# A change to a kernel

A Trainium2 kernel in raw Bass. Each change is traced through the code before it is run; then its result is given, and at the end why.

## The inputs

From the reference program:

~~~python
kernel_name = 'mk_hybrid_d2_jaxref_r8_2f9783'
~~~

The reference program's inputs, by name, type and shape:

~~~text
L0_attn_a_x: float32 [4, 512, 128]
L0_attn_a_w_qkv: float32 [128, 384]
L0_attn_a_w_proj: float32 [128, 128]
L0_attn_a_q_gamma: float32 [8]
L0_attn_a_q_beta: float32 [8]
L0_attn_a_k_gamma: float32 [8]
L0_attn_a_k_beta: float32 [8]
L0_attn_b_W_dq: float32 [128, 32]
L0_attn_b_W_uq: float32 [32, 128]
L0_attn_b_W_dkv: float32 [128, 32]
L0_attn_b_W_uk: float32 [32, 128]
L0_attn_b_W_uv: float32 [32, 128]
L0_attn_b_W_o: float32 [128, 128]
L0_ffn_Wqkv: float32 [6, 128, 3072]
L0_ffn_q_scale: float32 [6, 64]
L0_ffn_k_scale: float32 [6, 64]
L0_ffn_Wo: float32 [6, 1024, 128]
L0_ffn_ln_g: float32 [6, 128]
L0_ffn_ln_b: float32 [6, 128]
L0_ffn_W1: float32 [6, 128, 682]
L0_ffn_b1: float32 [6, 682]
L0_ffn_W2: float32 [6, 341, 128]
L0_ffn_b2: float32 [6, 128]
L1_attn_a_w_qkv: float32 [128, 384]
L1_attn_a_proj_matrix: float32 [16, 8, 32]
L1_attn_a_w_out: float32 [128, 128]
L1_attn_a_b_out: float32 [128]
L1_attn_b_w_qkv: float32 [3, 16, 8, 128]
L1_attn_b_w_o: float32 [128, 128]
L1_ffn_w_gate: int32 [384, 128]
L1_ffn_w_up: int32 [384, 128]
L1_ffn_w_down: int32 [128, 384]
~~~

## The kernel

This version passes the check below. Parts that the changes do not touch are left out, as marked.

~~~python
import numpy as np
from contextlib import ExitStack
import concourse.bass as bass
from concourse import mybir
from concourse.alu_op_type import AluOpType as ALU
F32 = mybir.dt.float32
BF16 = mybir.dt.bfloat16
I32 = mybir.dt.int32
ACT = mybir.ActivationFunctionType
AX = mybir.AxisListType
P = 128
BATCH, SEQ = 4, 512
TOK = BATCH * SEQ
EPS = 1e-5
DEPTH, HEADS, HD, WIN = 6, 16, 64, 32
INNER = HEADS * HD
QKV = 3 * INNER
FF = int(P * 4 * 2 / 3)
FF_ROWS = [min(P, FF - P * j) for j in range(3)]
TB = SEQ // P
KEYS = 2 * WIN
NEG = -1e30
SH, SD = 16, 8
SG = SH // 4
NORM_SCALE = 2.0 ** 16
AHEAD = 80
class Events:
    def __init__(self, sem, counted, name):
        self.sem, self.counted, self.name = sem, counted, name
        self.start = counted.get(name, 0)
    def at(self, n):
        return n + self.start
    def past(self, n):
        self.start += n
        self.counted[self.name] = self.counted.get(self.name, 0) + n
    def leave(self, n):
        self.counted[self.name] = self.counted.get(self.name, 0) + n
class Counts:
    def __init__(self, eng, turn, per_turn):
        self.eng, self.turn, self.per_turn, self.bases, self.ahead = eng, turn, per_turn, {}, 0
    def next(self):
        after = Counts(self.eng, self.turn, self.per_turn)
        after.bases, after.ahead = self.bases, self.ahead + 1
        return after
    def wait(self, e, n):
        k = self.per_turn[e]
        if k not in self.bases:
            base = self.turn * k
            self.bases[k] = base if isinstance(base, int) else self.eng.snap(base)
        self.eng.wait_ge(e.sem, self.bases[k] + (e.start + n + self.ahead * k))
# ... lines 51 to 83 left out
class Core:
    def __init__(self, nc, ctx, d):
# ... lines 86 to 94 left out
        self.ps = ctx.enter_context(nc.psum_tensor("ps", [P, 8, 512], F32))
        self.sems, self.counted = {}, {}
        self.arena = -(-nc.sbuf_base // 32) * 32
    def sb(self, ctx, name, shape, dt=F32):
        self.names += 1
        return ctx.enter_context(self.nc.sbuf_tensor(f"{name}_{self.names}", shape, dt))
    def events(self, *names):
        for n in names:
            if n not in self.sems:
                self.sems[n] = self.ctx.enter_context(self.nc.semaphore(n))
        got = [Events(self.sems[n], self.counted, n) for n in names]
        return got[0] if len(got) == 1 else got
    def region(self, start, size):
        at = [start]
        def place(name, shape, dt=F32):
            bytes_ = int(np.prod(shape[1:])) * (2 if dt == BF16 else 4)
            self.names += 1
            tile = self.nc.alloc_sbuf_tensor_at(f"{name}_{self.names}", shape, dt, offset=self.arena + at[0])
            at[0] += -(-bytes_ // 32) * 32
            assert at[0] <= start + size, (name, at[0] - start - size)
            return tile
        return place
EARLY, LATE = (0, 68160), (68160, 126976)
class Stage:
    def __init__(self, sync, gpsimd, tensor, scalar, vector):
        self.programs = {"sync": sync, "gpsimd": gpsimd, "tensor": tensor, "scalar": scalar, "vector": vector}
def weave(eng, name, stages, joins):
    now, taken = stages[0].programs[name](eng), 0
    for after, (start, pace) in zip(stages[1:], joins):
        for _ in range(start - taken):
            next(now)
        then, taken = after.programs[name](eng), 0
        for _ in now:
            for _ in range(pace):
                next(then)
                taken += 1
        now = then
    for _ in now:
        pass
def run(core, stages, joins=()):
    with core.nc.Block() as block:
        block.sync(lambda eng: weave(eng, "sync", stages, joins))
        block.gpsimd(lambda eng: weave(eng, "gpsimd", stages, joins))
        block.tensor(lambda eng: weave(eng, "tensor", stages, joins))
        block.scalar(lambda eng: weave(eng, "scalar", stages, joins))
        block.vector(lambda eng: weave(eng, "vector", stages, joins))
EPS_COL, LN_UP_COL = 0, 1
# ... lines 142 to 148 left out
        def _(sp):
            sp.dma_start(core.ident[:, :], d["identity"]).then_inc(loaded_id.sem, 16)
            sp.dma_start(xt[:, :, :], d["L0_attn_a_x"].rearrange("b (t p) c -> p (b t) c", p=P)).then_inc(loaded.sem, 16)
        @block.gpsimd
        def _(pool):
            pool.memset(core.mean_w[:, :], 1.0 / P).then_inc(made.sem, 1)
            pool.memset(core.small[:, EPS_COL:EPS_COL + 1], EPS).then_inc(made.sem, 1)
            pool.memset(core.small[:, LN_UP_COL:LN_UP_COL + 1], float(8.0 * np.log(2.0))).then_inc(made.sem, 1)
        @block.tensor
        def _(pe):
            pe.wait_ge(loaded_id.sem, 16)
            pe.wait_ge(loaded.sem, 16)
            for k in range(TOK // P):
                bank = k // 4 % 4
                last = pe.transpose(core.ps[:, bank, k % 4 * P:k % 4 * P + P], xt[:, k, :], core.ident[:, :])
                if k % 4 == 3:
                    last.then_inc(turned.sem, 1)
        @block.vector
        def _(dve):
            dve.wait_ge(loaded_id.sem, 16)
            dve.tensor_copy(core.ident16[:, :], core.ident[:, :])
            for b in range(BATCH):
                dve.wait_ge(turned.sem, b + 1)
                dve.tensor_copy(core.x[:, b * SEQ:(b + 1) * SEQ], core.ps[:, b, :]).then_inc(moved.sem, 1)
# ... lines 173 to 179 left out
        def _(pe):
            for k in range(TOK // P):
                last = pe.transpose(core.ps[:, k // 4, k % 4 * P:k % 4 * P + P], core.x[:, k * P:k * P + P], core.ident[:, :])
                if k % 4 == 3:
                    last.then_inc(turned.sem, 1)
        @block.vector
        def _(dve):
            for b in range(BATCH):
                dve.wait_ge(turned.sem, b + 1)
                dve.tensor_copy(yt[:, b * TB:b * TB + TB, :], core.ps[:, b, :].rearrange("p (t c) -> p t c", t=TB)).then_inc(moved.sem, 1)
        @block.sync
        def _(sp):
            for b in range(BATCH):
                sp.wait_ge(moved.sem, b + 1)
                sp.dma_start(d["out"][b].rearrange("(t p) c -> p t c", p=P), yt[:, b * TB:b * TB + TB, :]).then_inc(stored.sem, 16)
            sp.wait_ge(stored.sem, 16 * BATCH)
# ... lines 196 to 206 left out
        def _(pe):
            for b in range(BATCH):
                if add_z:
                    pe.wait_ge(added.sem, added.at(b + 1))
                pe.matmul(ps[:, b, :], core.mean_w[:, :], x[:, cols[b]], start=True, stop=True).then_inc(mean.sem, 1)
            for b in range(BATCH):
                pe.wait_ge(squared.sem, squared.at(b + 1))
                pe.matmul(ps[:, 4 + b, :], core.mean_w[:, :], q[:, cols[b]], start=True, stop=True).then_inc(var.sem, 1)
        @block.vector
        def _(dve):
            if add_z:
                for b in range(BATCH):
                    dve.tensor_tensor(x[:, cols[b]], x[:, cols[b]], z[:, cols[b]], ALU.add).then_inc(added.sem, 1)
            for b in range(BATCH):
                if add_z:
                    dve.wait_ge(added.sem, added.at(b + 1))
                dve.wait_ge(mean.sem, mean.at(b + 1))
                dve.tensor_tensor(c[:, cols[b]], x[:, cols[b]], ps[:, b, :], ALU.subtract).then_inc(centred.sem, 1)
            for b in range(BATCH):
                dve.wait_ge(rstd.sem, rstd.at(b + 1))
                dve.tensor_tensor(z[:, cols[b]], c[:, cols[b]], r[:, cols[b]], ALU.mult).then_inc(done.sem, 1)
        @block.scalar
        def _(act):
            act.preload_act_table_set("natural_log_exp_and_others")
            for b in range(BATCH):
                act.wait_ge(centred.sem, centred.at(b + 1))
                act.activation(q[:, cols[b]], c[:, cols[b]], ACT.Square).then_inc(squared.sem, 1)
            for b in range(BATCH):
                act.wait_ge(var.sem, var.at(b + 1))
                act.activation(r[:, cols[b]], ps[:, 4 + b, :], ACT.Ln, bias=core.small[:, EPS_COL:EPS_COL + 1]).then_inc(ln.sem, 1)
            for b in range(BATCH):
                act.wait_ge(ln.sem, ln.at(b + 1))
                act.activation(r[:, cols[b]], r[:, cols[b]], ACT.Exp, scale=-0.5).then_inc(rstd.sem, 1)
# ... lines 240 to 243 left out
def add_z_to_x(core):
    nc, x, z = core.nc, core.x, core.z
    with nc.Block() as block:
        @block.vector
        def _(dve):
            dve.tensor_tensor(x[:, :], x[:, :], z[:, :], ALU.add)
STEPS_A_TURN = 2 * TB
TURNS = DEPTH * BATCH
STEPS = TURNS * STEPS_A_TURN
WINDOWS = SEQ // WIN
FF_AT = [P * j for j in range(3)]
PRE = 18
LN_AT = {0: -17, 1: -14, 2: -11, 3: 4}
def local_block(core, attention):
# ... lines 258 to 263 left out
    sq_done, q_kept, ln_done, inv_done, exp_done, v_kept, band_set = ev("sq_done", "q_kept", "ln_done", "inv_done", "exp_done", "v_kept", "band_set")
# ... lines 265 to 274 left out
    LAG_TR, LAG_S, LAG_PN, LAG_AV = 1, 2, 3, 4
    N_STEPS = STEPS + 12
    PJ, TQ, TK, SB, VP, PO, FB = ps[:, 0:2, :], ps[:, 2, :], ps[:, 3, :], ps[:, 4, :], ps[:, 5, :], ps[:, 6, :], ps[:, 7, :]
    FF_LOADS_A_LAYER = 3
    def item(k, lag):
        m = k - lag
        return m if 0 <= m < STEPS else None
    def row_of(turn):
        return slice(turn % BATCH * SEQ, turn % BATCH * SEQ + SEQ)
    def ff_turn(k, at):
        turn, s = divmod(k - at, STEPS_A_TURN)
        return turn - 1 if s == 0 and 0 <= turn - 1 < TURNS else None
    early, late = core.region(*EARLY), core.region(*LATE)
# ... lines 288 to 324 left out
    def ln_batch(k, lag):
        return next((b for b, at in LN_AT.items() if at == k - lag), None)
    def ln_bank(b):
        return ps[:, attention.row_bank if b < 3 else 7, :]
    def ln_tiles(b):
        return (sq[:, 0, :], sq[:, 1, :], sq[:, 1, :]) if b < 3 else (fc[:, :], fq[:, :], fq[:, :])
    def cols_of(b):
        return slice(b * SEQ, b * SEQ + SEQ)
    def sync(sp):
        def load_ff(l):
            w2d = d["L0_ffn_W2"][l]
            sp.dma_start(w1[:, l % 2, :], d["L0_ffn_W1"][l]).then_inc(ld_ff[l % 2].sem, 16)
            sp.dma_start(w2[:, l % 2, 0:2, :], w2d[0:2 * P, :].rearrange("(k p) c -> p k c", p=P)).then_inc(ld_ff[l % 2].sem, 16)
            sp.dma_start(w2[0:FF_ROWS[2], l % 2, 2, :], w2d[2 * P:FF, :]).then_inc(ld_ff[l % 2].sem, 16)
        def load_wq(l):
            sp.dma_start(wq[l % 2][:, :], d["L0_ffn_Wqkv"][l, :, 0:2 * INNER]).then_inc(ld_wq[l % 2].sem, 16)
        def load_wvo(l):
            sp.dma_start(wvo[l % 2][:, :, :], core.wvo[l].rearrange("p (j c) -> p j c", j=4)).then_inc(ld_wvo[l % 2].sem, 16)
        for k in range(-PRE, N_STEPS):
# ... lines 344 to 348 left out
                for s, name in enumerate(("L0_ffn_q_scale", "L0_ffn_k_scale")):
                    by_half = d[name].rearrange("l (e c) -> l e c", e=2)
                    for e in range(2):
                        half = by_half[:, e, :][None, :, :].to_broadcast([P, DEPTH, HD // 2])
                        sp.dma_start(scales[:, :, 0, s, e, :], half).then_inc(ld_tables.sem, 16)
                        sp.dma_start(scales[:, :, 1, s, 1 - e, :], half).then_inc(ld_tables.sem, 16)
                sp.dma_start(bandf[:, :, :], d["band"].rearrange("p (v c) -> p v c", v=2)).then_inc(ld_tables.sem, 16)
                load_wvo(0)
            if k == 0:
                attention.all_free(sp)
                load_ff(0)
                for col, name in enumerate(("L0_ffn_ln_g", "L0_ffn_ln_b", "L0_ffn_b2")):
                    sp.dma_start(ffc[:, col, :], d[name].rearrange("l p -> p l"), allow_slow_non_contiguous=True).then_inc(ld_ffc.sem, 16)
                for half in range(2):
                    for j in range(3):
                        at = half * FF + FF_AT[j]
                        sp.dma_start(ffc[0:FF_ROWS[j], 3 + 3 * half + j, :], d["L0_ffn_b1"][:, at:at + FF_ROWS[j]].rearrange("l p -> p l"), allow_slow_non_contiguous=True).then_inc(ld_ffc.sem, 16)
            l, s = divmod(k - 2, BATCH * STEPS_A_TURN)
            l += 1
            if s == 0 and 1 <= l < DEPTH:
                if l >= 2:
                    sp.wait_ge(pj_ready.sem, pj_ready.at((l - 1) * BATCH * STEPS_A_TURN))
                load_wq(l)
                if l >= 2:
                    sp.wait_ge(vp_ready.sem, vp_ready.at((l - 1) * BATCH * WINDOWS))
                load_wvo(l)
            if s == 12 and 1 <= l < DEPTH:
                if l >= 2:
                    sp.wait_ge(w2_ready.sem, w2_ready.at((l - 1) * BATCH))
                load_ff(l)
            yield
    def gpsimd(pool):
        def shifted_row(turn):
            par = turn % 2
            col = turn % BATCH * SEQ
            pool.tensor_copy(xs[0:64, par, :], z[0:64, col:col + SEQ])
            pool.tensor_copy(xs[64:P, par, 1:SEQ], z[64:P, col:col + SEQ - 1]).then_inc(xs_done.sem, 1)
        for k in range(-PRE, N_STEPS):
            if k == -PRE:
                attention.early_free(pool)
                pool.memset(xs[:, :, 0:1], 0.0).then_inc(cleared.sem, 1)
                pool.wait_ge(cleared.sem, cleared.at(1))
            if (b := ln_batch(k, 4)) is not None and b < 2:
                pool.wait_ge(l_z.sem, l_z.at(b + 1))
                shifted_row(b)
                pool.wait_ge(xs_done.sem, xs_done.at(b + 1))
            if k == 0:
                attention.all_free(pool)
                pool.memset(kt[:, :, 0:WIN], 0.0).then_inc(cleared.sem, 1)
                pool.memset(fs[:, 0:1], 0.0).then_inc(cleared.sem, 1)
                pool.wait_ge(cleared.sem, cleared.at(3))
            m = item(k, LAG_TR)
            if m is not None:
                pool.wait_ge(rope_done.sem, rope_done.at(m + 1))
                pool.tensor_tensor(ra[:, m % 2, :, :], ra[:, m % 2, :, :], rb[:, :, :], ALU.add).then_inc(sum_done.sem, 1)
            if (a := ff_turn(k, 4)) is not None:
                pool.wait_ge(z_attn.sem, z_attn.at(a + 1))
# ... lines 406 to 420 left out
            if s == 2 and 2 <= turn + 1 < TURNS:
                if turn + 1 >= BATCH:
                    pool.wait_ge(z_ffn.sem, z_ffn.at(turn + 2 - BATCH))
                else:
                    pool.wait_ge(l_z.sem, l_z.at(turn + 2))
                pool.wait_ge(pj_ready.sem, pj_ready.at(turn * STEPS_A_TURN))
                pool.wait_ge(vp_ready.sem, vp_ready.at(turn * WINDOWS))
                pool.wait_ge(qkr_done.sem, qkr_done.at(k - LAG_TR + 1))
# ... lines 429 to 437 left out
    def tensor(pe):
        def values(n):
            turn, v = divmod(n, WINDOWS)
            l = turn // BATCH
            if n % (BATCH * WINDOWS) == 0:
                pe.wait_ge(ld_wvo[l % 2].sem, ld_wvo[l % 2].at(16 * (l // 2 + 1)))
            if n:
                pe.wait_ge(v_kept.sem, v_kept.at(n))
            for j in range(4):
                last = pe.matmul(VP[32 * j:32 * j + 32, :], xs[:, turn % 2, v * WIN:v * WIN + WIN], wvo[l % 2][:, j, :], start=True, stop=True)
            last.then_inc(vp_ready.sem, 1)
        def gate(a, j):
            l = a // BATCH
            at = FF + FF_AT[j]
            pe.matmul(FB[0:FF_ROWS[j], :], w1[:, l % 2, at:at + FF_ROWS[j]], fh[:, :], start=True, stop=True).then_inc(gate_ready.sem, 1)
        def value(a, j):
            l = a // BATCH
            at = FF_AT[j]
            pe.matmul(FB[0:FF_ROWS[j], :], w1[:, l % 2, at:at + FF_ROWS[j]], fh[:, :], start=True, stop=True).then_inc(value_ready.sem, 1)
        for k in range(-PRE, N_STEPS):
            if (b := ln_batch(k, 0)) is not None:
                attention.row_free(pe)
                attention.x_final(pe, b)
                if 1 <= b < 3:
                    pe.wait_ge(l_ln.sem, l_ln.at(b))
                pe.matmul(ln_bank(b), core.mean_w[:, :], x[:, cols_of(b)], start=True, stop=True).then_inc(l_mean.sem, 1)
            if (b := ln_batch(k, 1)) is not None:
                pe.wait_ge(l_squared.sem, l_squared.at(b + 1))
                pe.matmul(ln_bank(b), core.mean_w[:, :], ln_tiles(b)[1], start=True, stop=True).then_inc(l_var.sem, 1)
            if k == 0:
                attention.all_free(pe)
                pe.wait_ge(cleared.sem, cleared.at(3))
            if (a := ff_turn(k, 9)) is not None:
                pe.wait_ge(gate_kept.sem, gate_kept.at(3 * a + 2))
                gate(a, 2)
            if (a := ff_turn(k, 10)) is not None:
                pe.wait_ge(fm_done.sem, fm_done.at(3 * a + 1))
                value(a, 1)
            m = item(k, 0)
            if m is not None:
# ... lines 478 to 521 left out
                pe.matmul(FB, core.mean_w[:, :], fs[:, :], start=True, stop=True).then_inc(mean_ready.sem, 1)
            m = item(k, LAG_AV)
            if m is not None:
                turn, s = divmod(m, STEPS_A_TURN)
                t, up = divmod(s, 2)
                pe.wait_ge(pturned.sem, pturned.at(m + 1))
                pe.wait_ge(v_kept.sem, v_kept.at(turn * WINDOWS + 4 * t + 4))
                if s == 0 and turn:
                    pe.wait_ge(z_kept.sem, z_kept.at(turn))
                for i in range(2):
                    for half in (1, 0):
                        for w in range(TB):
                            v = TB * t + w - 1 + half
                            if v < 0:
                                continue
                            last = pe.matmul(PO[32 * w:32 * w + 32, t * P:t * P + P], pt[:, m % 2, i * TB + w, half, :], vs[:, v, 2 * up + i, :],
                                             start=up == 0 and i == 0 and half == 1, stop=up == 1 and i == 1 and half == 0, skip_group_check=True)
                last.then_inc(av_ready.sem, 1)
            if (a := ff_turn(k, 7)) is not None:
# ... lines 541 to 588 left out
    def scalar(act):
        def keep_values(n):
            turn, v = divmod(n, WINDOWS)
            act.wait_ge(vp_ready.sem, vp_ready.at(n + 1))
            if turn:
                last_use = min(2 * ((v + 1) // TB) + 1, STEPS_A_TURN - 1)
                act.wait_ge(av_ready.sem, av_ready.at((turn - 1) * STEPS_A_TURN + last_use + 1))
            act.activation(vs[:, v, :, :].rearrange("p u c -> p (u c)"), VP, ACT.Copy).then_inc(v_kept.sem, 1)
        def keep_gate(a, j):
            rows = FF_ROWS[j]
            l = a // BATCH
            act.wait_ge(bias_done.sem, bias_done.at(2 * l + 2))
            act.wait_ge(gate_ready.sem, gate_ready.at(3 * a + j + 1))
            act.activation(graw[0:rows, j, :], FB[0:rows, :], ACT.Identity, bias=ffb[0:rows, l % 2, 1, j:j + 1]).then_inc(gate_kept.sem, 1)
        for k in range(-PRE, N_STEPS):
            if (b := ln_batch(k, 0)) is not None:
                act.wait_ge(l_centred.sem, l_centred.at(b + 1))
                act.activation(ln_tiles(b)[1], ln_tiles(b)[0], ACT.Square).then_inc(l_squared.sem, 1)
            if (b := ln_batch(k, 1)) is not None:
                act.wait_ge(l_var.sem, l_var.at(b + 1))
                act.activation(ln_tiles(b)[2], ln_bank(b), ACT.Ln, bias=core.small[:, EPS_COL:EPS_COL + 1]).then_inc(l_ln.sem, 1)
                act.wait_ge(l_ln.sem, l_ln.at(b + 1))
                act.activation(ln_tiles(b)[2], ln_tiles(b)[2], ACT.Exp, scale=-0.5).then_inc(l_rstd.sem, 1)
            if k == 0:
                attention.all_free(act)
            m = item(k, 0)
            if m is not None:
                act.wait_ge(pj_ready.sem, pj_ready.at(m + 1))
                if m:
                    act.wait_ge(ss_done.sem, ss_done.at(m))
                act.activation(sq[:, :, :], PJ, ACT.Square).then_inc(sq_done.sem, 1)
            if (a := ff_turn(k, 6)) is not None:
                act.wait_ge(var_ready.sem, var_ready.at(a + 1))
                act.activation(fq[:, :], FB, ACT.Ln, bias=core.small[:, EPS_COL:EPS_COL + 1]).then_inc(fln_done.sem, 1)
# ... lines 623 to 633 left out
            if (a := ff_turn(k, 3)) is not None:
                act.wait_ge(av_ready.sem, av_ready.at((a + 1) * STEPS_A_TURN))
                if a:
                    act.wait_ge(zt_ready.sem, zt_ready.at(a))
                act.activation(zt[:, :], PO, ACT.Copy).then_inc(z_kept.sem, 1)
            m = item(k, LAG_S)
            if m is not None:
# ... lines 641 to 643 left out
                for n in range(8):
                    last = act.activation(pr[:, m % 2, n, :], SB[:, n * KEYS:n * KEYS + KEYS], ACT.Exp, bias=neg[:, m % 2, n:n + 1])
                last.then_inc(exp_done.sem, 1)
            before = m
            m = item(k, LAG_TR)
# ... lines 649 to 651 left out
            if before is not None and before + 1 < STEPS:
                kind = 0 if (before + 1) % STEPS_A_TURN < 2 else 1
                act.wait_ge(exp_done.sem, exp_done.at(before + 1))
                act.activation(SB.rearrange("p (i c) -> p i c", i=2), bandf[:, kind, None, :].to_broadcast([P, 2, TB * KEYS]), ACT.Copy).then_inc(band_set.sem, 1)
            m = item(k, 0)
# ... lines 657 to 675 left out
    def vector(dve):
        def tables(l):
            for kind in range(2):
                dve.tensor_tensor(rope[l % 2][:, kind, :, :], base[:, kind, :, :],
                                  scales[:, l, kind, :, :, :].rearrange("p s e c -> p (s e c)")[:, None, :].to_broadcast([P, TB, 2 * HD]), ALU.mult).then_inc(tables_done.sem, 1)
        def product(a, j):
            rows, l = FF_ROWS[j], a // BATCH
            dve.wait_ge(value_ready.sem, value_ready.at(3 * a + j + 1))
            dve.wait_ge(gelu_done.sem, gelu_done.at(a + 1))
            dve.scalar_tensor_tensor(fm[0:rows, j, :], FB[0:rows, :], ffb[0:rows, l % 2, 0, j:j + 1], gl[0:rows, j, :], ALU.add, ALU.mult).then_inc(fm_done.sem, 1)
        for k in range(-PRE, N_STEPS):
# ... lines 687 to 692 left out
                dve.tensor_tensor(ln_tiles(b)[0], x[:, cols_of(b)], ln_bank(b), ALU.subtract).then_inc(l_centred.sem, 1)
            if (b := ln_batch(k, 2)) is not None:
                dve.wait_ge(l_rstd.sem, l_rstd.at(b + 1))
                dve.tensor_tensor(z[:, cols_of(b)], ln_tiles(b)[0], ln_tiles(b)[2], ALU.mult).then_inc(l_z.sem, 1)
            if k == -6:
                dve.wait_ge(ld_tables.sem, ld_tables.at(16 * 11))
                dve.tensor_copy(band[:, :], bandf[:, 0, :]).then_inc(tables_done.sem, 1)
                tables(0)
            if k == 0:
                attention.all_free(dve)
            m = item(k, LAG_S)
            if m is not None:
                dve.wait_ge(s_ready.sem, s_ready.at(m + 1))
                dve.tensor_reduce(neg[:, m % 2, :], SB.rearrange("p (n c) -> p n c", c=KEYS), AX.X, ALU.max, negate=True).then_inc(max_done.sem, 1)
            m = item(k, LAG_PN)
            if m is not None:
                dve.wait_ge(den_done.sem, den_done.at(m + 1))
                if m >= 2:
                    dve.wait_ge(pn_done.sem, pn_done.at(m - 1))
# ... lines 712 to 768 left out
            if m is not None:
                dve.wait_ge(exp_done.sem, exp_done.at(m + 1))
                dve.tensor_reduce(den[:, m % 2, :], pr[:, m % 2, :, :], AX.X, ALU.add).then_inc(den_done.sem, 1)
            m = item(k, LAG_PN)
# ... lines 773 to 802 left out
    for par in range(2):
        ld_wq[par].leave(16 * DEPTH // 2)
        ld_wvo[par].leave(16 * DEPTH // 2)
        ld_ff[par].leave(16 * FF_LOADS_A_LAYER * DEPTH // 2)
    def early_free(eng):
        eng.wait_ge(vp_ready.sem, vp_ready.at(TURNS * WINDOWS))
        eng.wait_ge(rope_done.sem, rope_done.at(STEPS))
        eng.wait_ge(ss_done.sem, ss_done.at(STEPS))
        eng.wait_ge(band_set.sem, band_set.at(STEPS - 1))
    def turns_free(eng):
        eng.wait_ge(tk_ready.sem, tk_ready.at(STEPS))
    def attention_free(eng):
        eng.wait_ge(av_ready.sem, av_ready.at(STEPS))
    def z_final(eng, b):
        eng.wait_ge(z_ffn.sem, z_ffn.at(TURNS - BATCH + b + 1))
    stage = Stage(sync, gpsimd, tensor, scalar, vector)
    stage.early_free, stage.turns_free, stage.attention_free, stage.z_final = early_free, turns_free, attention_free, z_final
    return stage
def swiglu(core, first):
    nc, d, x, z, ps = core.nc, core.d, core.x, core.z, core.ps
    ld_w, floated, scaled, turned, kept = core.events("sw_ld", "sw_floated", "sw_scaled", "sw_turned", "sw_kept")
    gate_mm, up_mm, y_mm, silu_done, h_done, added = core.events("sw_gate", "sw_up", "sw_y", "sw_silu", "sw_h", "sw_added")
    T = 3
    per_turn = {gate_mm: T, up_mm: T, silu_done: T, h_done: T, y_mm: 1, added: 1}
    if first:
        size = 3 * T * P * 4
        core.sw = core.region(sum(LATE) - size, size)("sw", [P, 3, T, P])
    w = core.sw
    if first:
        with ExitStack() as ctx:
            wi = core.sb(ctx, "wi", [P, 3, T, P], I32)
            wf = core.sb(ctx, "wf", [P, 3, T, P])
            block = ctx.enter_context(nc.Block())
            @block.sync
            def _(sp):
                sp.dma_start(wi[:, 0, :, :], d["L1_ffn_w_gate"].rearrange("(t p) c -> p t c", p=P)).then_inc(ld_w.sem, 16)
                sp.dma_start(wi[:, 1, :, :], d["L1_ffn_w_up"].rearrange("(t p) c -> p t c", p=P)).then_inc(ld_w.sem, 16)
                sp.dma_start(wi[:, 2, :, :], d["L1_ffn_w_down"].rearrange("p (t c) -> p t c", c=P)).then_inc(ld_w.sem, 16)
            @block.vector
            def _(dve):
                dve.wait_ge(ld_w.sem, 48)
                dve.tensor_copy(wf[:, :, :, :], wi[:, :, :, :]).then_inc(floated.sem, 1)
                dve.wait_ge(floated.sem, 1)
                dve.tensor_scalar(wf[:, :, :, :], wf[:, :, :, :], float(np.float32(1.0 / 127.0)), None, ALU.mult).then_inc(scaled.sem, 1)
                for k in range(3):
                    dve.wait_ge(turned.sem, k + 1)
                    dve.tensor_copy(w[:, k, :, :], ps[:, k, 0:T * P].rearrange("p (t c) -> p t c", t=T)).then_inc(kept.sem, 1)
            @block.tensor
            def _(pe):
                pe.wait_ge(scaled.sem, 1)
                for k in range(3):
                    for t in range(T):
                        last = pe.transpose(ps[:, k, t * P:t * P + P], wf[:, k, t, :], core.ident[:, :])
                    last.then_inc(turned.sem, 1)
# ... lines 857 to 880 left out
        def _(act):
            act.sem_inc(silu_done.sem, AHEAD)
            act.preload_act_table(ACT.Silu)
            with act.Fori(0, BATCH) as b:
                turn = Counts(act, b, per_turn)
                for t in range(T):
                    turn.wait(gate_mm, t + 1)
                    turn.wait(h_done, t + 1 - T)
                    act.activation(sg[:, t, :], ps[:, t, :], ACT.Silu).then_inc(silu_done.sem, 1)
# ... lines 890 to 905 left out
PARTS = 3
STACK = PARTS * PARTS * SD
M_ROW = STACK
TWO_ONES = float(np.array([0x3F803F80], np.uint32).view(np.float32)[0])
def load_output_weights(core, sp, wp, w, sem):
    rows = w.rearrange("(g j c) m -> j c g m", g=SG, j=4)
    for j in range(4):
        sp.dma_start(wp[32 * j:32 * j + SD, :, :], rows[j]).then_inc(sem, 16)
ROW_ITEMS = BATCH * SH
ROW_GROUPS = BATCH * SG
def small_attention(core, kind, local=None):
# ... lines 917 to 931 left out
    NP = len(q_pieces)
    if kind == "latent":
        Q_BANKS, K_BANKS, AV_BANK, MISC_BANK, ROW_BANK = (1, 2, 3), (4, 5), 6, 7, 0
    else:
        Q_BANKS, K_BANKS, AV_BANK, MISC_BANK, ROW_BANK = (0, 1, 2), (3, 4), 5, 6, 7
    LAG = 7
    RING = 8
    TURN_VW, MAKE_VW = -25, -24
    AV_AT = {1: (0,), 2: (1,), 3: (2, 3)}
    FIRST, LAST = -SH - 11, ROW_ITEMS + LAG + 10
# ... lines 942 to 944 left out
    s_mm, mt_mm, st_mm, av_mm, sum_mm, y_mm = ev("sa_s_mm", "sa_mt_mm", "sa_st_mm", "sa_av_mm", "sa_sum_mm", "sa_y_mm")
    squared, row_ln, row_rstd, latent_kept, q_kept, k_kept, qk_squared, qk_ln, qk_rstd = ev(
        "n_squared", "n_ln", "n_rstd", "sa_latent_kept", "sa_q_kept", "sa_k_kept", "sa_qk_squared", "sa_qk_ln", "sa_qk_rstd")
    exp_done, out_kept, ln_done, recip_done = ev("sa_exp_done", "sa_out_kept", "sa_ln_done", "sa_recip_done")
    x_summed, centred, row_done, v_kept, max_done, mcut_done, out_normed, added = ev(
        "n_added", "n_centred", "n_done", "sa_v_kept", "sa_max_done", "sa_mcut_done", "sa_out_normed", "sa_added")
    qk_normed, qk_ready, cut_done = ev("sa_qk_normed", "sa_qk_ready", "sa_cut_done")
    cut_stored, ld_low, ld_high, *ld_m = ev("sa_cut_stored", "sa_ld_low", "sa_ld_high", "sa_ld_m_even", "sa_ld_m_odd")
    vw_turned, vw_made, vw_kept_act, vw_kept_dve, vw_out_act, vw_out_dve = ev(
        "vw_turned", "vw_made", "vw_kept_act", "vw_kept_dve", "vw_out_act", "vw_out_dve")
    ld_vw = ev(*(f"vw_ld_{l}" for l in range(DEPTH)))
    vw_stored = ev("vw_stored_even", "vw_stored_odd")
    loads = 2 * PARTS
    SLOT = PARTS * SD
    STACK_AT = (7, 9, 11)
    pieces = nc.dram_tensor(f"{kind}_pieces", (BATCH, PARTS, 2, P, SEQ), BF16, kind="Internal").ap()
    if kind == "norm":
        core.wvo = nc.dram_tensor("wvo_scratch", (DEPTH, P, 4 * 4 * P), F32, kind="Internal").ap()
    def layer_at(k, at):
        l, s = divmod(k - at, 2)
        return l if kind == "norm" and s == 0 and 0 <= l < DEPTH else None
    def batch_at(k, at):
        b, s = divmod(k - at, SH)
        return b + 1 if s == 0 and 0 <= b + 1 < BATCH else None
    def group_at(k, at):
        g, s = divmod(k - LAG - at, 4)
        return g if s == 0 and 0 <= g < ROW_GROUPS else None
    def head_at(k, lag):
        return k - lag if 0 <= k - lag < ROW_ITEMS else None
    def cols_of(b):
        return slice(b * SEQ, b * SEQ + SEQ)
    early, late = core.region(*EARLY), core.region(*LATE)
# ... lines 977 to 984 left out
    lat = early("lat", [32, 2, 2, SEQ]) if kind == "latent" else None
    cmask = early("cmask", [P, P], BF16)
    nm = early("nm", [P, 2, 4, TB])
    mf = early("mf", [4 * TB, P])
    m1 = early("m1", [4 * TB, P])
    gb = early("gb", [P, 4])
    va = late("va", [P, 2, TB, SH, 32])
    qs1, ks1 = late("qs", [P, SH, SEQ], BF16), late("ks", [P, SH, SEQ], BF16)
    pt = late("pt", [P, RING, width])
    rr = late("rr", [P, 2, SEQ])
    on = late("on", [P, SG, SEQ])
    rest = early if kind == "norm" else late
    mcut = rest("mcut", [4 * TB, 2, PARTS, P], BF16)
    sums = rest("sums", [P, P])
    wp = rest("wp", [P, SG, P])
    ou = rest("ou", [P, 2, SEQ])
    qs, ks = (qs0, qs1), (ks0, ks1)
    if kind == "norm":
        wv = [pt[:, 2 + l, 0:INNER] for l in range(DEPTH)]
        wo = [pt[:, 2 + l, INNER:2 * INNER].rearrange("p (k c) -> p k c", c=P) for l in range(DEPTH)]
        wvo = [pt[:, i, :].rearrange("p (j c) -> p j c", j=4) for i in range(2)]
# ... lines 1006 to 1014 left out
    if kind != "latent":
        with nc.Block() as block:
            @block.gpsimd
            def _(pool):
                pool.memset(wp[:, :, :], 0.0).then_inc(prep_pool.sem, 1)
                pool.memset(tmp[:, 3, :], 0.0).then_inc(prep_pool.sem, 1)
                pool.memset(va[:, :, :, :, :], 0.0).then_inc(prep_pool.sem, 1)
                pool.wait_ge(prep_pool.sem, prep_pool.at(3))
                pool.memset(va[:, :, :, :, SD:SD + 1], 1.0).then_inc(prep_pool.sem, 1)
# ... lines 1024 to 1043 left out
            def _(dve):
                dve.wait_ge(ld_w.sem, ld_w.at(16 * n_ld))
                if kind == "norm":
# ... lines 1047 to 1051 left out
                    dve.tensor_tensor(by_channel(w[:, 0:2, :]), by_head(tmp[:, 0:2, :]),
                                      mean[:, :, :, None].to_broadcast([P, 2, SH, SD]), ALU.subtract).then_inc(prep_dve.sem, 1)
                    dve.tensor_copy(w[:, 2, :], tmp[:, 2, :])
                    dve.tensor_scalar(gb[:, 0:2], gb[:, 0:2], scale, None, ALU.mult).then_inc(prep_dve.sem, 1)
# ... lines 1056 to 1069 left out
                def _(pe):
                    pe.wait_ge(ld_w.sem, ld_w.at(16 * n_ld))
                    for s in range(3):
                        last = pe.transpose(ps[:, 0, s * P:s * P + P], tmp[:, s, :], core.ident[:, :])
                    last.then_inc(prep_pe.sem, 1)
                    for g in range(SG):
                        pe.wait_ge(prep_dve.sem, prep_dve.at(2 + g))
                        pe.transpose(ps[:, 1, g * P:g * P + P], tmp[:, 3, :], core.ident[:, :]).then_inc(prep_pe.sem, 1)
    def sync(sp):
        def store_cut(b, p):
            sp.wait_ge(cut_done.sem, cut_done.at(5 * b + 2 * p + 1))
            sp.dma_start(pieces[b, p].rearrange("s r t -> r s t"), cut[:, p, :, :]).then_inc(cut_stored.sem, 16)
        def stack(b, s, p, heads, done):
            rows = (qs, ks)[s][b % 2][SLOT * p:SLOT * p + SLOT, heads, :]
            if s == 0:
                of_part = pieces[b, p, 0].rearrange("(c h) t -> c h t", c=SD)[:, heads, :].rearrange("c h t -> c (h t)")
                sp.dma_start(rows, of_part[:, None, :].to_broadcast([SD, PARTS, rows.shape[1] * SEQ])).then_inc(done.sem, 16)
            else:
                all_parts = pieces[b, :, 1].rearrange("e (c h) t -> c e h t", c=SD)[:, :, heads, :].rearrange("c e h t -> c e (h t)")
                sp.dma_start(rows, all_parts).then_inc(done.sem, 16)
        def maxima(g):
            b, gb_ = divmod(g, SG)
            sp.wait_ge(mcut_done.sem, mcut_done.at(6 * g + 6))
            for c in range(PARTS):
                sp.dma_start(qs[b % 2][M_ROW + c:M_ROW + c + 1, 4 * gb_:4 * gb_ + 4, :].rearrange("o h (i t) -> o (h i) t", i=TB), mcut[:, g % 2, c, :]).then_inc(ld_m[g % 2].sem, 16)
        for k in range(FIRST, LAST):
# ... lines 1096 to 1109 left out
            if (b := batch_at(k, 1)) is not None:
                for p in range(PARTS):
                    store_cut(b, p)
                if b == 0:
                    sp.wait_ge(ones_set.sem, ones_set.at(1))
                    sp.wait_ge(cut_stored.sem, cut_stored.at(16 * PARTS))
                    for heads, done in ((slice(0, SH // 2), ld_low), (slice(SH // 2, SH), ld_high)):
                        for p in range(PARTS):
                            stack(b, 0, p, heads, done)
                            stack(b, 1, p, heads, done)
            for p, at in enumerate(STACK_AT):
                if (b := batch_at(k, at)) is not None and b >= 1:
                    if p == 0:
                        sp.wait_ge(cut_stored.sem, cut_stored.at(16 * PARTS * (b + 1)))
                        if b == 1:
                            sp.wait_ge(ones_set.sem, ones_set.at(2))
                        if b >= 2:
                            sp.wait_ge(st_mm.sem, st_mm.at(NP * SH * (b - 1)))
                    stack(b, 0, p, slice(0, SH), ld_low)
                    stack(b, 1, p, slice(0, SH), ld_low)
            yield
    def gpsimd(pool):
        def set_ones(par):
            rows = ks[par][:, :, :].rearrange("r h t -> r (h t)").bitcast(F32)
            pool.memset(rows, TWO_ONES).then_inc(ones_set.sem, 1)
            pool.wait_ge(ones_set.sem, ones_set.at(par + 1))
# ... lines 1136 to 1179 left out
    def tensor(pe):
        ROW = ps[:, ROW_BANK, :]
        def values(b):
            for t in range(TB):
                if kind == "latent":
                    last = pe.matmul(ROW[:, t * P:t * P + P], lat[:, b % 2, 1, t * P:t * P + P], mean8[0:32, :], start=True, stop=True)
                else:
                    last = pe.matmul(ROW[:, t * P:t * P + P], hb[:, b % 2, t * P:t * P + P], w[:, 2, :], start=True, stop=True)
            last.then_inc(v_mm.sem, 1)
# ... lines 1189 to 1344 left out
    def scalar(act):
        ROW = ps[:, ROW_BANK, :]
# ... lines 1347 to 1389 left out
        for k in range(FIRST, LAST):
# ... lines 1391 to 1402 left out
            if (h := head_at(k, LAG)) is not None:
# ... lines 1404 to 1408 left out
                for n_, piece in enumerate(k_pieces):
# ... lines 1410 to 1412 left out
                    act.wait_ge(st_mm.sem, st_mm.at(i_ + 1))
                    act.activation(pt[:, h % RING, col:col + cols], ps[:, K_BANKS[i_ % 2], 0:cols], ACT.Exp).then_inc(exp_done.sem, 1)
            if (g := group_at(k, 10)) is not None:
                act.wait_ge(sum_mm.sem, sum_mm.at(g + 1))
# ... lines 1417 to 1432 left out
    def vector(dve):
        ROW = ps[:, ROW_BANK, :]
        def keep_values(b):
            dve.wait_ge(v_mm.sem, v_mm.at(b + 1))
            if b == 0:
                dve.wait_ge(prep_pool.sem, prep_pool.at(2 if kind == "latent" else 4))
            if b >= 2:
                dve.wait_ge(av_mm.sem, av_mm.at(SG * (b - 1)))
            dve.tensor_copy(va[:, b % 2, :, :, 0:SD], ROW.rearrange("p (t h c) -> p t h c", t=TB, h=SH)).then_inc(v_kept.sem, 1)
        for k in range(FIRST, LAST):
            if kind == "latent" and k == FIRST + 3:
# ... lines 1444 to 1462 left out
            if k % 4 == 0 and 0 <= k // 4 - 1 < ROW_GROUPS:
# ... lines 1464 to 1466 left out
                if g >= 2:
                    dve.wait_ge(ld_m[g % 2].sem, ld_m[g % 2].at(16 * PARTS * (g // 2)))
                dve.tensor_copy(mf[:, :], ps[0:4 * TB, MISC_BANK, 0:P]).then_inc(mcut_done.sem, 1)
                dve.wait_ge(mcut_done.sem, mcut_done.at(6 * g + 1))
# ... lines 1471 to 1538 left out
    for e in ld_m:
        e.leave(16 * PARTS * ROW_GROUPS // 2)
    def early_free(eng):
        eng.wait_ge(st_mm.sem, st_mm.at(NP * SH * (BATCH - 1)))
        eng.wait_ge(v_mm.sem, v_mm.at(BATCH))
        eng.wait_ge(cut_stored.sem, cut_stored.at(16 * PARTS * BATCH))
    def x_final(eng, b):
        eng.wait_ge(added.sem, added.at(b + 1))
    def row_free(eng):
        eng.wait_ge(v_kept.sem, v_kept.at(BATCH))
        if kind == "norm":
            eng.wait_ge(qk_ln.sem, qk_ln.at(2 * BATCH))
        else:
            eng.wait_ge(k_kept.sem, k_kept.at(BATCH))
    def all_free(eng):
        eng.wait_ge(added.sem, added.at(BATCH))
    stage = Stage(sync, gpsimd, tensor, scalar, vector)
    stage.early_free, stage.x_final, stage.row_free, stage.all_free, stage.row_bank = early_free, x_final, row_free, all_free, ROW_BANK
    return stage
def linear_attention(core):
    nc, d, x, z, ps = core.nc, core.d, core.x, core.z, core.ps
    ev = core.events
    ld_w, prep_pool, prep_dve = ev("la_ld_w", "la_prep_pool", "la_prep_dve")
    proj_mm, feat_mm, kv_mm, out_mm, sum_mm, y_mm = ev("la_proj_mm", "la_feat_mm", "la_kv_mm", "la_out_mm", "la_sum_mm", "la_y_mm")
    qk_kept, exp_done, out_kept, ln_done, recip_done = ev("la_qk_kept", "la_exp_done", "la_out_kept", "la_ln_done", "la_recip_done")
    row_kept, v_kept, feat_done, kv_kept, out_normed, added = ev(
        "la_row_kept", "la_v_kept", "la_feat_done", "la_kv_kept", "la_out_normed", "la_added")
    TILES = TB + SG
# ... lines 1567 to 1574 left out
    KV_BANK, SUM_BANK = 2, 3
    with ExitStack() as ctx:
# ... lines 1577 to 1597 left out
        def _(pool):
            pool.memset(wp[:, :, :], 0.0).then_inc(prep_pool.sem, 1)
            pool.memset(cols[:, 1:2], 1e-8).then_inc(prep_pool.sem, 1)
            pool.memset(va[:, :, :, :], 0.0).then_inc(prep_pool.sem, 1)
            pool.wait_ge(prep_pool.sem, prep_pool.at(3))
            pool.memset(va[:, :, :, SD:SD + 1], 1.0).then_inc(prep_pool.sem, 1)
        @block.sync
        def _(sp):
            sp.dma_start(w[:, :, :], d["L1_attn_a_w_qkv"].rearrange("p (s c) -> p s c", s=3)).then_inc(ld_w.sem, 16)
            sp.dma_start(pm[:, :], d["L1_attn_a_proj_matrix"].rearrange("h c f -> (h c) f")).then_inc(ld_w.sem, 16)
            sp.dma_start(hoc[:, :], d["head_of_channel"]).then_inc(ld_w.sem, 16)
            sp.dma_start(own[:, :], d["own_head"]).then_inc(ld_w.sem, 16)
            sp.dma_start(sums[:, :], d["sum_rows"]).then_inc(ld_w.sem, 16)
            sp.dma_start(cols[:, 0:1], d["L1_attn_a_b_out"].rearrange("(c a) -> c a", a=1)).then_inc(ld_w.sem, 16)
            sp.wait_ge(prep_pool.sem, prep_pool.at(1))
            load_output_weights(core, sp, wp, d["L1_attn_a_w_out"], ld_w.sem)
        @block.tensor
        def _(pe):
# ... lines 1616 to 1619 left out
            with pe.Fori(0, BATCH) as b:
                turn = Counts(pe, b, per_turn)
                turn.wait(row_kept, 1)
                turn.wait(out_kept, 0)
                for s in range(2):
                    last = pe.matmul(ps[:, s, :], w[:, s, :], hb[:, :], start=True, stop=True)
# ... lines 1626 to 1631 left out
                for i in range(TILES):
                    turn.wait(exp_done, i - 3)
                    if i < TB:
                        pe.matmul(ps[:, 4 + i % 4, :], qk[:, 1, i * P:i * P + P], feat_w[:, :, :].rearrange("p h f -> p (h f)"),
# ... lines 1636 to 1649 left out
                for g in range(SG + 2):
                    if g < SG:
                        turn.wait(feat_done, TB + g + 1)
                        turn.wait(out_kept, g - 1)
                        pe.matmul(ps[:, g % 2, :], kv[:, g, :], feats[:, TB + g, :], start=True, stop=True).then_inc(out_mm.sem, 1)
                    if 1 <= g < SG + 1:
                        turn.wait(out_kept, g)
                        turn.wait(ln_done, g - 1)
                        pe.matmul(ps[:, SUM_BANK, :], sums[:, :], ou[:, (g - 1) % 2, :], start=True, stop=True).then_inc(sum_mm.sem, 1)
# ... lines 1659 to 1663 left out
        def _(act):
# ... lines 1665 to 1668 left out
            with act.Fori(0, BATCH) as b:
# ... lines 1670 to 1673 left out
                for i in range(TILES):
                    turn.wait(feat_mm, i + 1)
                    turn.wait(feat_done, i - 1)
                    act.activation(fe[:, i % 2, :], ps[:, 4 + i % 4, :], ACT.Exp)
                    act.activation(fr[:, i % 2, :], ps[:, 4 + i % 4, :], ACT.Relu).then_inc(exp_done.sem, 1)
                for g in range(SG + 1):
                    if g < SG:
                        turn.wait(out_mm, g + 1)
                        turn.wait(out_normed, g - 1)
                        act.activation(ou[:, g % 2, :], ps[:, g % 2, :], ACT.Copy).then_inc(out_kept.sem, 1)
                    if g >= 1:
                        turn.wait(sum_mm, g)
# ... lines 1686 to 1689 left out
        def _(dve):
# ... lines 1691 to 1694 left out
            dve.tensor_tensor(feat_w[:, :, :], pm[:, None, :].to_broadcast([P, SH, 32]),
                              hoc[:, :, None].to_broadcast([P, SH, 32]), ALU.mult).then_inc(prep_dve.sem, 1)
            with dve.Fori(0, BATCH) as b:
                turn = Counts(dve, b, per_turn)
# ... lines 1699 to 1701 left out
                turn.wait(kv_mm, 0)
                dve.tensor_copy(va[:, :, :, 0:SD], ps[:, SUM_BANK, :].rearrange("p (t h c) -> p t h c", t=TB, h=SH)).then_inc(v_kept.sem, 1)
                for i in range(TILES):
                    turn.wait(exp_done, i + 1)
                    turn.wait(kv_mm, 0)
                    if i >= TB:
                        turn.wait(out_mm, i - TB + 1 - SG)
                    dve.scalar_tensor_tensor(feats[:, i, :], fe[:, i % 2, :], 1.0, fr[:, i % 2, :], ALU.min, ALU.add).then_inc(feat_done.sem, 1)
                turn.wait(kv_mm, 1)
                turn.wait(out_mm, 0)
# ... lines 1712 to 1721 left out
    ld_w.past(160)
    prep_pool.past(4)
    prep_dve.past(1)
_INS = ["L0_attn_a_x", "L0_attn_a_w_qkv", "L0_attn_a_w_proj", "L0_attn_a_q_gamma", "L0_attn_a_q_beta",
        "L0_attn_a_k_gamma", "L0_attn_a_k_beta", "L0_attn_b_W_dq", "L0_attn_b_W_uq", "L0_attn_b_W_dkv",
        "L0_attn_b_W_uk", "L0_attn_b_W_uv", "L0_attn_b_W_o", "L0_ffn_Wqkv", "L0_ffn_q_scale", "L0_ffn_k_scale",
        "L0_ffn_Wo", "L0_ffn_ln_g", "L0_ffn_ln_b", "L0_ffn_W1", "L0_ffn_b1", "L0_ffn_W2", "L0_ffn_b2",
        "L1_attn_a_w_qkv", "L1_attn_a_proj_matrix", "L1_attn_a_w_out", "L1_attn_a_b_out",
        "L1_attn_b_w_qkv", "L1_attn_b_w_o", "L1_ffn_w_gate", "L1_ffn_w_up", "L1_ffn_w_down"]
INTO_LOCAL = (SH + 11 + ROW_ITEMS - 1, 1)
INTO_LATENT = (PRE + STEPS, 2)
def build(nc, d):
    with ExitStack() as ctx:
        core = Core(nc, ctx, d)
        load_and_transpose(core)
        norm = small_attention(core, "norm")
        first = local_block(core, norm)
        latent = small_attention(core, "latent", first)
        second = local_block(core, latent)
        run(core, [norm, first, latent, second], [INTO_LOCAL, INTO_LATENT, INTO_LOCAL])
        normalise(core, True)
        linear_attention(core)
        normalise(core, False)
        swiglu(core, True)
        run(core, [small_attention(core, "plain")])
        normalise(core, False)
        swiglu(core, False)
        turn_and_store(core)
def kernel(**inputs):
# ... lines 1751 to 1758 left out
    for name, a in laid.items():
        arrays[f"in_{name}"] = a
        d[name] = nc.dram_tensor(f"in_{name}", a.shape, _mybir.dt.from_np(a.dtype), kind="ExternalInput").ap()
    d["out"] = nc.dram_tensor("out", (BATCH, SEQ, P), _mybir.dt.float32, kind="ExternalOutput").ap()
# ... lines 1763 to 1766 left out
~~~

## The check

Each version is built for the chip and then run in the instruction-level simulator with its race detector on. The run must end, and the outputs must be finite and agree with the reference within bounds. A version can fail by a data race, a semaphore race, a deadlock, NaN or inf, wrong values, a read of memory that it has not written, or a refusal by the build. The simulator fills memory that was never written with NaN and refuses most reads of bytes that still belong to an earlier tile.

## Change 1, to the kernel above

~~~diff
--- before.py
+++ after.py
@@ -124,8 +124,8 @@
         for _ in range(start - taken):
             next(now)
         then, taken = after.programs[name](eng), 0
-        for _ in now:
-            for _ in range(pace):
+        for n, _ in enumerate(now):
+            for _ in range(pace[min(n, len(pace) - 1)]):
                 next(then)
                 taken += 1
         now = then
@@ -355,7 +355,7 @@
                 sp.dma_start(bandf[:, :, :], d["band"].rearrange("p (v c) -> p v c", v=2)).then_inc(ld_tables.sem, 16)
                 load_wvo(0)
             if k == 0:
-                attention.all_free(sp)
+                attention.heads_free(sp)
                 load_ff(0)
                 for col, name in enumerate(("L0_ffn_ln_g", "L0_ffn_ln_b", "L0_ffn_b2")):
                     sp.dma_start(ffc[:, col, :], d[name].rearrange("l p -> p l"), allow_slow_non_contiguous=True).then_inc(ld_ffc.sem, 16)
@@ -363,9 +363,11 @@
                     for j in range(3):
                         at = half * FF + FF_AT[j]
                         sp.dma_start(ffc[0:FF_ROWS[j], 3 + 3 * half + j, :], d["L0_ffn_b1"][:, at:at + FF_ROWS[j]].rearrange("l p -> p l"), allow_slow_non_contiguous=True).then_inc(ld_ffc.sem, 16)
-            l, s = divmod(k - 2, BATCH * STEPS_A_TURN)
+            l, s = divmod(k - 6, BATCH * STEPS_A_TURN)
             l += 1
             if s == 0 and 1 <= l < DEPTH:
+                if l == 1:
+                    attention.all_free(sp)
                 if l >= 2:
                     sp.wait_ge(pj_ready.sem, pj_ready.at((l - 1) * BATCH * STEPS_A_TURN))
                 load_wq(l)
@@ -393,7 +395,7 @@
                 shifted_row(b)
                 pool.wait_ge(xs_done.sem, xs_done.at(b + 1))
             if k == 0:
-                attention.all_free(pool)
+                attention.heads_free(pool)
                 pool.memset(kt[:, :, 0:WIN], 0.0).then_inc(cleared.sem, 1)
                 pool.memset(fs[:, 0:1], 0.0).then_inc(cleared.sem, 1)
                 pool.wait_ge(cleared.sem, cleared.at(3))
@@ -465,7 +467,7 @@
                 pe.wait_ge(l_squared.sem, l_squared.at(b + 1))
                 pe.matmul(ln_bank(b), core.mean_w[:, :], ln_tiles(b)[1], start=True, stop=True).then_inc(l_var.sem, 1)
             if k == 0:
-                attention.all_free(pe)
+                attention.heads_free(pe)
                 pe.wait_ge(cleared.sem, cleared.at(3))
             if (a := ff_turn(k, 9)) is not None:
                 pe.wait_ge(gate_kept.sem, gate_kept.at(3 * a + 2))
@@ -528,6 +530,8 @@
                 pe.wait_ge(v_kept.sem, v_kept.at(turn * WINDOWS + 4 * t + 4))
                 if s == 0 and turn:
                     pe.wait_ge(z_kept.sem, z_kept.at(turn))
+                if m == 0:
+                    attention.all_free(pe)
                 for i in range(2):
                     for half in (1, 0):
                         for w in range(TB):
@@ -610,7 +614,7 @@
                 act.wait_ge(l_ln.sem, l_ln.at(b + 1))
                 act.activation(ln_tiles(b)[2], ln_tiles(b)[2], ACT.Exp, scale=-0.5).then_inc(l_rstd.sem, 1)
             if k == 0:
-                attention.all_free(act)
+                attention.heads_free(act)
             m = item(k, 0)
             if m is not None:
                 act.wait_ge(pj_ready.sem, pj_ready.at(m + 1))
@@ -699,7 +703,7 @@
                 dve.tensor_copy(band[:, :], bandf[:, 0, :]).then_inc(tables_done.sem, 1)
                 tables(0)
             if k == 0:
-                attention.all_free(dve)
+                attention.heads_free(dve)
             m = item(k, LAG_S)
             if m is not None:
                 dve.wait_ge(s_ready.sem, s_ready.at(m + 1))
@@ -826,7 +830,7 @@
     per_turn = {gate_mm: T, up_mm: T, silu_done: T, h_done: T, y_mm: 1, added: 1}
     if first:
         size = 3 * T * P * 4
-        core.sw = core.region(sum(LATE) - size, size)("sw", [P, 3, T, P])
+        core.sw = core.region(LATE[0] + 98304, size)("sw", [P, 3, T, P])
     w = core.sw
     if first:
         with ExitStack() as ctx:
@@ -955,6 +959,7 @@
     ld_vw = ev(*(f"vw_ld_{l}" for l in range(DEPTH)))
     vw_stored = ev("vw_stored_even", "vw_stored_odd")
     loads = 2 * PARTS
+    LAST_TILES = 8 * SEQ * 4 + 4 * P * 4 + P * 4 + 2 * PARTS * P * 2 + 64
     SLOT = PARTS * SD
     STACK_AT = (7, 9, 11)
     pieces = nc.dram_tensor(f"{kind}_pieces", (BATCH, PARTS, 2, P, SEQ), BF16, kind="Internal").ap()
@@ -991,9 +996,11 @@
     va = late("va", [P, 2, TB, SH, 32])
     qs1, ks1 = late("qs", [P, SH, SEQ], BF16), late("ks", [P, SH, SEQ], BF16)
     pt = late("pt", [P, RING, width])
+    rest = early
+    if kind != "norm":
+        late = rest = core.region(LATE[0] + LATE[1] - LAST_TILES, LAST_TILES)
     rr = late("rr", [P, 2, SEQ])
     on = late("on", [P, SG, SEQ])
-    rest = early if kind == "norm" else late
     mcut = rest("mcut", [4 * TB, 2, PARTS, P], BF16)
     sums = rest("sums", [P, P])
     wp = rest("wp", [P, SG, P])
@@ -1550,10 +1557,14 @@
             eng.wait_ge(qk_ln.sem, qk_ln.at(2 * BATCH))
         else:
             eng.wait_ge(k_kept.sem, k_kept.at(BATCH))
+    def heads_free(eng):
+        eng.wait_ge(av_mm.sem, av_mm.at(ROW_GROUPS))
+        eng.wait_ge(exp_done.sem, exp_done.at(NP * ROW_ITEMS))
+        eng.wait_ge(out_kept.sem, out_kept.at(ROW_GROUPS))
     def all_free(eng):
         eng.wait_ge(added.sem, added.at(BATCH))
     stage = Stage(sync, gpsimd, tensor, scalar, vector)
-    stage.early_free, stage.x_final, stage.row_free, stage.all_free, stage.row_bank = early_free, x_final, row_free, all_free, ROW_BANK
+    stage.early_free, stage.x_final, stage.row_free, stage.heads_free, stage.all_free, stage.row_bank = early_free, x_final, row_free, heads_free, all_free, ROW_BANK
     return stage
 def linear_attention(core):
     nc, d, x, z, ps = core.nc, core.d, core.x, core.z, core.ps
@@ -1728,8 +1739,8 @@
         "L0_ffn_Wo", "L0_ffn_ln_g", "L0_ffn_ln_b", "L0_ffn_W1", "L0_ffn_b1", "L0_ffn_W2", "L0_ffn_b2",
         "L1_attn_a_w_qkv", "L1_attn_a_proj_matrix", "L1_attn_a_w_out", "L1_attn_a_b_out",
         "L1_attn_b_w_qkv", "L1_attn_b_w_o", "L1_ffn_w_gate", "L1_ffn_w_up", "L1_ffn_w_down"]
-INTO_LOCAL = (SH + 11 + ROW_ITEMS - 1, 1)
-INTO_LATENT = (PRE + STEPS, 2)
+INTO_LOCAL = (SH + 11 + ROW_ITEMS - 6, (1,))
+INTO_LATENT = (PRE + STEPS, (2, 2, 3, 3, 4, 4, 4, 3, 2, 1, 2, 1))
 def build(nc, d):
     with ExitStack() as ctx:
         core = Core(nc, ctx, d)
~~~

### Trace

1. Hunks in order.
- `weave`: `pace` becomes a tuple indexed by the step `n`, with its last entry repeated.
- Local `sync`: `all_free` becomes `heads_free` at k == 0. The layer loads move from `k - 2` to `k - 6`, and layer 1 gets `all_free(sp)`.
- Local `gpsimd`, `tensor`, `scalar`, `vector`: `heads_free` at k == 0. `tensor` also gets `all_free(pe)` before the first write of PO (bank 6).
- `swiglu`: `core.sw` moves to `LATE[0] + 98304`.
- `small_attention`: `LAST_TILES` is added. For latent and plain, rr, on, mcut, sums, wp and ou move to the tail of LATE. `heads_free` waits on `av_mm`, `exp_done` and `out_kept`.
- Joins: `INTO_LOCAL = (85, (1,))`, and `INTO_LATENT = (210, 12 paces)`.

2. Weave arithmetic, first join. The attention range is FIRST = -27 to LAST - 1 = 80, which is 108 steps. The old start of 90 left 18 steps, so local k = 0 followed the end of the norm stage. The start is now 16+11+64-6 = 85, leaving 23 steps. Step n pairs norm k = 58+n with local k = n-18. Norm 76 precedes local 0, norm 79 precedes local 3, and norm 80 precedes local 4. `pace[min(n, 0)]` is 1 throughout, so `taken` is 23.

3. Weave, second join. Local has 18+192+12 = 222 steps. 210-23 are run first, leaving 12, one per pace entry. The sum 2+2+3+3+4+4+4+3+2+1+2+1 is 31. Latent therefore runs k = -27..3, where it formerly ran -27..-4. The third join needs `range(85 - 31)`, which is positive, and every `next` stays inside its range. No StopIteration escapes.

4. Does local k = 0 wait for something its own engine has yet to issue? ACT waits `out_kept.at(16)` after norm k = 76. The printed ACT line `group_at(k, 10)` waits `sum_mm` for group 15 at k = 7+60+10 = 77. The sum reads the kept output, so `out_kept` belongs before that, at 76 or earlier if it has a step of its own. The exact line is left out. The last exp is at `head_at(k, 7)`, h = 63, k = 70, which is well before. The AV line is left out, but it precedes `out_kept`. The likely placement closes this; the unseen line keeps a small risk.

5. Are the counts in `heads_free` right? `keep_values` in the attention uses `av_mm.at(SG * (b - 1))`, so there are SG increments a batch and 16 in all. Exp increments once per k piece after `st_mm.at(i_ + 1)`, and `early_free` counts st as `NP * SH` per batch, so 64 heads give NP*64. `out_kept` should be one per group; its line is left out. The counts agree with what is printed.

6. LN steps now run earlier. Local k = -17, -14 and -11 pair with norm 59, 62 and 65. `x_final(pe, 2)` needs `added` = 3, from group 11. LAST leaves at most a group lag of 13 (80-67), so group 11 ends by k = 51+13 = 64, one step before 65. `early_free` at norm 58 needs st of head 47, which is at k = 54, and the pieces of batch 3, stored at k = 33. Both are already issued.

7. Local k = 4. b == 3 uses `ps[:, 7, :]` after `x_final(pe, 3)`, which waits `added` = 4. PE reaches it after norm k = 80. DVE issues its norm k = 80 before its own local k = 4, and its local k ≤ 3 depends on no work that waits for `added` = 4. No cycle appears.

8. PSUM under `heads_free`. In norm, AV is 5, MISC 6, ROW 7. Local k = 0..3 uses banks 0 to 4 and VP in 5. Bank 5 is released by `out_kept`. PO in 6 has the new `all_free(pe)` at m == 0, placed before the matmuls at k = 4. In latent, AV is 6 and MISC 7. FB and the batch 3 LN use bank 7 only from k = 4 on, after `added` = 4. Banks 1 to 5 carry scores, whose last reader precedes or is the exp counted by `exp_done`. The banks of the sum and y matmuls are left out; MISC fits the new waits. ACT touches PO only after `av_ready`, hence after `all_free`.

9. Layer loads at `k - 6`. k = 6 gives l = 1, s = 0. Negative k gives l = 0, so nothing loads early. `all_free(sp)` comes after the norm weave has finished, and it precedes both `load_wq(1)` and `load_wvo(1)`. Layer 1 is first used at m = 32, and PE values wait on `ld_wvo`. l = 2 loads at k = 38, waiting `pj_ready` = 32, already issued on PE. l = 5 loads at k = 134 with use at 160. `load_ff(1)` is at k = 18, with its use after k = 40. Semaphore totals are unchanged.

10. Tail bytes: rr 4096, on 8192, ou 4096, wp 2048, sums 512, mcut 1536, sum 20480. `LAST_TILES` = 16384+2048+512+1536+64 = 20544, so the region assert holds. The tail starts at offset 126976-20544 = 106432 within LATE. va is 16384 and qs1 plus ks1 are 32768, so pt starts at 49152. In norm, pt with width 2048 takes 65536, then rr and on reach 126976 exactly, unchanged. For the other kinds the width is left out. The masked causal form would give 512+384+256+128 = 1280, ending at 90112, below both 98304 and 106432.

11. `core.sw` takes 4608 bytes at 98304..102912, between that pt end and the tail. Its old place at the region end would now collide with the plain tail, so the move matches. It must outlive the plain attention, and no plain tile reaches it if width ≤ 1536. The swiglu temporaries wi and wf are 4608 bytes each, placed from low addresses.

12. Local late tiles against the live tail. After `heads_free`, rr, on, ou and wp are still read for the last groups. The local writers from k = 0 include `load_ff(0)`, ffc, `kt` and `fs` memsets, vs and pr. The layout is left out (lines 288 to 324). Layer 1 weights wq[1] and wvo[1] are 8192 bytes each, and exactly these were given `all_free`. fc and fq are written at k = 4 behind `x_final`. In norm, wp, sums, ou and mcut lie in EARLY as they did, beside the local early tiles. Nothing printed shows an overlap.

13. z for batch 3 appears by k = 203, but latent k ≤ 3 only adds z of batches 0 and 1. `attention_free` needs PE at k = 195, where latent is at -20..-18 against the old -21..-20. Does bank 7 lose an order through DVE program order? The maxima are copied at latent k = 4, and head 3 is not scored before k = 3, which follows local 203. The last paces 1, 2, 1 keep that. The placement of the va memset and its wait is left out, so a cycle there cannot be excluded.

14. Weighing. The riskiest new access is local work on LATE tiles and banks while the last y groups finish. Bank 6 is closed by `attention.all_free(pe)`, bank 7 by `x_final(pe, 3)`, and the second weight buffers by `all_free(sp)`. The residual risks are a data race in the unseen local layout, then a deadlock from an unseen latent wait. The forecast is that the version passes.

Verdict before the run: it passes the check (chance of passing: 75 in 100).

### Result

The version passed the check. It also gave the right result on a Trainium2 chip.

## Why change 1 passed

A near version read memory that it had not written, or went out of bounds:

~~~text
RuntimeError: Attempt to read data for sbuf tensor sw_157_63873 (id: 162) accessed memory that's potentially conflicting with
  - wp_184_64085 (line 112, 
~~~

From that version to this one:

~~~diff
--- before.py
+++ after.py
@@ -831,5 +831,5 @@
     if first:
         size = 3 * T * P * 4
-        core.sw = core.region(sum(LATE) - size, size)("sw", [P, 3, T, P])
+        core.sw = core.region(LATE[0] + 98304, size)("sw", [P, 3, T, P])
     w = core.sw
     if first:
~~~

The easiest place to break is `core.sw`. It is filled once, in `swiglu(core, True)`, then read again by `swiglu(core, False)` after the plain attention has run. Its bytes must therefore avoid every plain tile.

The change moves rr, on, mcut, sums, wp and ou of the latent and plain kinds to the last 20544 bytes of LATE, offsets 106432 to 126976. Within them wp lies at 120768..122816 and ou at 122816..126912. The near version kept `core.region(sum(LATE) - size, size)`, which puts the 4608 bytes of sw at 122368..126976. That covers the last 448 bytes of wp and all 4096 of ou. Its message names exactly that: a read of `sw` conflicting with `wp`.

`core.region(LATE[0] + 98304, size)` gives 98304..102912, which ends 3520 bytes before the tail. It clears pt for any width up to 1536; the plain width is left out. The rule comes from the code and the message: a tile kept across a stage may share no byte with that stage's tiles.

The earlier start of the local block is guarded by `heads_free`, by `attention.all_free(pe)` before the first PO matmul, and by `all_free(sp)` before the layer 1 weights.

The trace in hindsight. The forecast was right. Step 11 decided it: the old place of sw collides with the new plain tail, which the near version's message confirms; step 10's tail of 20544 bytes at offset 106432 recounts correctly. The joins (85, 23 steps, 31 latent steps) also recount. Step 4 rested on the unseen `out_kept` line, step 10 on a guessed width of 1280, step 11 on a guessed place for wi and wf, step 12 on the unseen local layout, and step 13 on unseen latent waits. The pass settles the doubts left open there for the simulator: no race from the local layout and no cycle in the latent waits. The run on the chip gave the right result too.

To carry over. When a change moves a stage's tiles to the end of a shared region, compute in bytes where every tile kept across that stage lies, and check it against both the moved tiles and those before them.
